# A change to a kernel

A Trainium2 kernel in Tile. Each change is traced through the code before it is run; then its result is given, and at the end why.

## The inputs

From the reference program:

~~~python
kernel_name = 'mk_adj_preln_d2_adj_512_d2737d'
def setup_inputs(seed: int = 0):
    np.random.seed(seed)
    _w = jnp.asarray
    def _rec_inputs():
        import jax
        import jax.numpy as jnp
        _gk = jax.random.key(seed)
        x = 7.22e-05 + 1 * jax.random.normal(jax.random.fold_in(_gk, 1), (64, 256, 512), jnp.float32)
        _a = jax.random.bernoulli(jax.random.fold_in(_gk, 2), 0.03125, (256, 256))
        _af = _a.astype(jnp.float32)
        adj = _af
        return x, adj
    x, adj = _rec_inputs()
    def _L0_gnn_setup():
        import jax, jax.numpy as jnp
        import numpy as np
        B, N, D = (8, 2048, 512)
        key = jax.random.key(seed)
        k1, k2, k3, k4, k5 = jax.random.split(key, 5)
        neuron_states = jax.random.normal(k1, (B, N, D), dtype=jnp.float32)
        adjacency = jax.random.randint(k2, (N, N), 0, 2).astype(jnp.float32)
        scale = 1.0 / np.sqrt(D)
        Wq = jax.random.normal(k3, (D, D), dtype=jnp.float32) * scale
        Wk = jax.random.normal(k4, (D, D), dtype=jnp.float32) * scale
        Wv = jax.random.normal(k5, (D, D), dtype=jnp.float32) * scale
        return {'neuron_states': neuron_states, 'adjacency': adjacency, 'Wq': Wq, 'Wk': Wk, 'Wv': Wv}
    _L0_gnn_all = _L0_gnn_setup()
    _L0_gnn_in = {k: v for k, v in _L0_gnn_all.items() if k in ('Wq', 'Wk', 'Wv', )}
    del _L0_gnn_all
    def _L1_gnn_setup():
        import jax, jax.numpy as jnp
        import numpy as np
        B, N, D, O = (8, 4096, 512, 512)
        key = jax.random.key(seed)
        k1, k2, k3, k4 = jax.random.split(key, 4)
        x = jax.random.normal(k1, (B, N, D), dtype=jnp.float32)
        adj = jax.random.uniform(k2, (N, N), dtype=jnp.float32)
        weight = jax.random.normal(k3, (D, O), dtype=jnp.float32) * 0.02
        bias = jax.random.normal(k4, (O,), dtype=jnp.float32) * 0.02
        return {'x': x, 'adj': adj, 'weight': weight, 'bias': bias}
    _L1_gnn_all = _L1_gnn_setup()
    _L1_gnn_in = {k: v for k, v in _L1_gnn_all.items() if k in ('weight', 'bias', )}
    del _L1_gnn_all
    return {
        "x": x,
        "adj": adj,
        "L0_gnn_Wq": _L0_gnn_in["Wq"],
        "L0_gnn_Wk": _L0_gnn_in["Wk"],
        "L0_gnn_Wv": _L0_gnn_in["Wv"],
        "L1_gnn_weight": _L1_gnn_in["weight"],
        "L1_gnn_bias": _L1_gnn_in["bias"],
    }
~~~

## The kernel

This version passes the check below.

~~~python
from contextlib import ExitStack
import concourse.bass as bass
import concourse.tile as tile
from concourse import mybir
from concourse.bass import ts
from concourse.masks import make_identity
from concourse._compat import with_exitstack
F32 = mybir.dt.float32
F32R = mybir.dt.float32r
I32 = mybir.dt.int32
AF = mybir.ActivationFunctionType
ALU = mybir.AluOpType
EngineType = mybir.EngineType
EPS = 1e-5
@with_exitstack
def kernel_body(
    ctx: ExitStack,
    tc: tile.TileContext,
    x: bass.AP,
    adj: bass.AP,
    wq: bass.AP,
    wk: bass.AP,
    wv: bass.AP,
    weight: bass.AP,
    bias: bass.AP,
    out: bass.AP,
):
    nc = tc.nc
    P = 128
    B, N, D = x.shape
    DC = D // P
    NC = N // P
    NB = 2
    TC = NB * NC
    T = NB * N
    NP = B // NB
    HD = D // 2
    HT_ = T // 2
    HC = DC // 2
    S = 32
    xs = x.rearrange("(i b) (c p) d -> i p b c d", b=NB, p=P)
    outs = out.rearrange("(i b) (c p) d -> i p b c d", b=NB, p=P)
    const = ctx.enter_context(tc.tile_pool(name="const", bufs=1))
    twice = ctx.enter_context(tc.tile_pool(name="twice", bufs=2))
    work = ctx.enter_context(tc.tile_pool(name="work", bufs=1))
    whole = ctx.enter_context(tc.tile_pool(name="whole", bufs=2))
    small = ctx.enter_context(tc.tile_pool(name="small", bufs=3))
    ps_m = ctx.enter_context(tc.tile_pool(name="ps_m", bufs=8, space=bass.MemoryType.PSUM))
    X, H, HL, G, GS, V, R, H2, Y = ({} for _ in range(9))
    ring = [const.tile([P, NB, NC, D], F32, name=f"x_ring{n}") for n in range(5)]
    blocks = const.tile([P, TC, DC, P], F32, name="blocks")
    def load(i):
        X[i] = ring[i % len(ring)]
        nc.sync.dma_start(out=X[i], in_=xs[i])
    wq_sb = work.tile([P, DC, D], F32, tag="g", name="wq_sb")
    wk_sb = work.tile([P, DC, D], F32, tag="v", name="wk_sb")
    wv_sb = work.tile([P, DC, D], F32, tag="yt", name="wv_sb")
    adj_sb = const.tile([P, NC, N], F32, name="adj_sb")
    w_sb = const.tile([P, DC, D], F32, name="w_sb")
    bias_bc = const.tile([P, D], F32, name="bias_bc")
    nc.gpsimd.dma_start(out=adj_sb, in_=adj.rearrange("(c p) n -> p c n", p=P))
    for e in range(DC):
        nc.sync.dma_start(out=wq_sb[:, e], in_=wq[e * P : (e + 1) * P, :])
        nc.scalar.dma_start(out=wk_sb[:, e], in_=wk[e * P : (e + 1) * P, :])
    ident = const.tile([P, P], F32, name="ident")
    make_identity(nc, ident)
    ones = const.tile([P, 1], F32, name="ones")
    nc.gpsimd.memset(ones, 1.0)
    warm = const.tile([P, P], F32, name="warm")
    nc.gpsimd.memset(warm, 0.0)
    load(0)
    nc.sync.dma_start(out=wv_sb, in_=wv.rearrange("(c p) d -> p c d", p=P))
    load(1)
    load(2)
    nc.sync.dma_start(out=w_sb, in_=weight.rearrange("(c p) d -> p c d", p=P))
    load(3)
    load(4)
    nc.gpsimd.dma_start(
        out=bias_bc, in_=bass.AP(tensor=bias.tensor, offset=bias.offset, ap=[[0, P], [1, D]])
    )
    def flat(t):
        return t.rearrange("p b c d -> p (b c) d")
    def right_blocks(w):
        return lambda j, k: w[:, j * HC : (j + 1) * HC, k * HD : (k + 1) * HD]
    def right_operands(b, t):
        sub = nc.vector.tensor_sub
        steps = [
            lambda: sub(t[1], b(1, 1), b(0, 1)),
            lambda: sub(b(0, 1), b(0, 1), b(0, 0)),
            lambda: sub(t[0], b(1, 1), b(0, 1)),
            lambda: sub(t[2], b(1, 0), t[0]),
        ]
        return {1: b(0, 0), 2: b(1, 0), 3: b(1, 1), 4: t[2], 5: b(0, 1), 6: t[0], 7: t[1]}, steps
    def weight_operands(w, name):
        t = const.tile([P, 3, HC, HD], F32, name=f"{name}_t")
        return right_operands(right_blocks(w), [t[:, n] for n in range(3)])
    def run(steps):
        for step in steps:
            step()
    def left_blocks(at):
        return lambda i, j: at[:, j * HC : (j + 1) * HC, i]
    def left_operands(pool, at, tag, i):
        s = pool.tile([P, 3, HC, HT_], F32, tag=tag, name=f"{tag}_{i}")
        a = left_blocks(at)
        v = nc.vector
        steps = [
            lambda: v.tensor_sub(s[:, 0], a(0, 0), a(1, 0)),
            lambda: v.tensor_add(a(1, 0), a(1, 0), a(1, 1)),
            lambda: v.tensor_sub(s[:, 1], a(1, 0), a(0, 0)),
            lambda: v.tensor_sub(s[:, 2], a(0, 1), s[:, 1]),
        ]
        return (
            {1: a(0, 0), 2: a(0, 1), 3: s[:, 2], 4: a(1, 1), 5: a(1, 0), 6: s[:, 1], 7: s[:, 0]},
            steps,
        )
    def winograd(product, take, side={}, early=False):
        bank_a = ps_m.tile([P, 512], F32, tag="pm", name="bank_a")
        bank_c = ps_m.tile([P, 512], F32, tag="pm", name="bank_c")
        bank_b = ps_m.tile([P, 512], F32, tag="pm", name="bank_b")
        order = [
            (bank_a, 1, True, 0, 0, True),
            (bank_c, 5, True, 1, 1, True),
            (bank_a, 6, False, 0, 1, True),
            (bank_c, 3, False, 0, 1, False),
            (bank_a, 7, False, 1, 1, False),
            (bank_b, 2, True, 0, 0, False),
            (bank_a, 4, False, 1, 0, True),
        ]
        if early:
            order.insert(1, order.pop(5))
        for at, (bank, n, start, i, k, first) in enumerate(order):
            product(bank, n, start)
            take(i, k, bank, first)
            for work_item in side.get(at, ()):
                work_item()
    def product_tokens_moving(left, right):
        def product(bank, n, start):
            for e in range(HC):
                for d in range(HC):
                    nc.tensor.matmul(
                        bank[:, e * HT_ : (e + 1) * HT_], right[n][:, d, ts(e, P)], left[n][:, d, :],
                        start=(start and e == 0 and d == 0), stop=(d == HC - 1),
                        skip_group_check=True,
                    )
        return product
    def product_weights_moving(left, right):
        def product(bank, n, start):
            for b in range(NB):
                for d in range(HC):
                    nc.tensor.matmul(
                        bank[:, b * HD : (b + 1) * HD], left[n][:, d, ts(b, P)], right[n][:, d, :],
                        start=(start and b == 0 and d == 0), stop=(d == HC - 1),
                        skip_group_check=True,
                    )
        return product
    def product_of_tokens(left, right):
        def product(bank, n, start):
            for b in range(NB):
                for d in range(HC):
                    nc.tensor.matmul(
                        bank[:, ts(b, P)], right[n][:, d, ts(b, P)], left[n][:, d, ts(b, P)],
                        start=(start and b == 0 and d == 0), stop=(d == HC - 1),
                        skip_group_check=True,
                    )
        return product
    def norm(src):
        st = small.tile([P, TC, 6], F32, tag="st", name="st")
        mv = small.tile([P, TC, 2], F32, tag="mv", name="mv")
        rs = small.tile([P, TC], F32, tag="rs", name="rs")
        nb = small.tile([P, TC], F32, tag="nb", name="nb")
        def chunk(c):
            nc.vector.bn_stats(st[:, c, :], src[:, c, :])
            nc.vector.bn_aggr(mv[:, c, :], st[:, c, :])
        def root():
            nc.vector.tensor_scalar(rs, mv[:, :, 1], 0.0, EPS, op0=ALU.max, op1=ALU.add)
            nc.scalar.activation(rs, rs, AF.Sqrt)
        def end():
            nc.vector.reciprocal(rs, rs)
            nc.vector.scalar_tensor_tensor(nb, mv[:, :, 0], -1.0, rs, op0=ALU.mult, op1=ALU.mult)
        def relu(dst, c):
            nc.scalar.activation(
                dst, src[:, c, :], AF.Relu, bias=nb[:, c : c + 1], scale=rs[:, c : c + 1]
            )
        return [(lambda c=c: chunk(c)) for c in range(TC)], root, end, relu
    def ln0(i):
        if i == 0:
            H[i] = blocks.rearrange("p c d e -> p c (d e)")
        else:
            H[i] = work.tile([P, TC, D], F32, tag="h", name=f"h_{i}")
        h = H[i]
        chunks, root, end, relu = norm(flat(X[i]))
        return chunks, root, end, [(lambda c=c: relu(h[:, c, :], c)) for c in range(TC)]
    def new_ht(i):
        return twice.tile([P, DC, NC, NB * P], F32, tag="ht", name=f"ht_{i}")
    def transposes_by_matmul(i):
        h, ht = H.pop(i), new_ht(i)
        for d in range(DC):
            pt = ps_m.tile([P, T], F32, tag="pm", name="pt")
            for half in range(NC):
                for b in range(NB):
                    nc.tensor.transpose(
                        pt[:, ts(half * NB + b, P)], h[:, b * NC + half, ts(d, P)], ident
                    )
            nc.scalar.copy(ht[:, d].rearrange("p h t -> p (h t)"), pt)
        HL[i], sums = left_operands(twice, ht, "hs", i)
        return sums
    def place_blocks(i):
        h = H.pop(i)
        hv = h.rearrange("p c (d e) -> p c d e", e=P)
        for j in range(P // S):
            for k in range(P // S):
                nc.sync.dma_start(
                    out=blocks[ts(j, S), :, :, ts(k, S)], in_=hv[ts(k, S), :, :, ts(j, S)]
                )
    def transpose_blocks(i):
        ht = new_ht(i)
        by_half = blocks.rearrange("p (b h) d n -> p b h d n", b=NB)
        def step(d, half):
            nc.vector.transpose(
                ht[:, d, half].rearrange("p (b n) -> p b n", b=NB), by_half[:, :, half, d]
            )
        HL[i], sums = left_operands(twice, ht, "hs", i)
        return [(lambda d=d, k=k: step(d, k)) for d in range(DC) for k in range(NC)], sums
    def project_g(i, side={}):
        g = work.tile([P, DC, NC, HT_], F32, tag="g", name=f"g_{i}")
        def take(t, k, bank, first):
            dst = g[:, k * HC : (k + 1) * HC, t, :]
            src = bank.rearrange("p (e t) -> p e t", e=HC)
            if first:
                nc.scalar.copy(dst, src)
            else:
                nc.vector.tensor_add(dst, src, dst)
        winograd(product_tokens_moving(HL[i], m_right), take, side)
        t = work.tile([P, 3, HC, HT_], F32, tag="gt", name=f"gt_{i}")
        G[i], GS[i] = right_operands(
            lambda j, k: g[:, j * HC : (j + 1) * HC, k], [t[:, n] for n in range(3)]
        )
    def project_v(i, side={}, tag="v"):
        V[i] = work.tile([P, NB, NC, D], F32, tag=tag, name=f"v_{i}")
        def take(t, k, bank, first):
            dst = V[i][:, :, t, k * HD : (k + 1) * HD]
            src = bank.rearrange("p (b e) -> p b e", b=NB)
            if first:
                nc.scalar.copy(dst, src)
            else:
                nc.vector.tensor_add(dst, src, dst)
        winograd(product_weights_moving(HL[i], wv_right), take, side)
    def scores(i, side={}):
        left, right = HL.pop(i), G.pop(i)
        rel = work.tile([P, NB, NC, N], F32, tag="rel", name=f"rel_{i}")
        placed = work.tile([P, NB, NC, NC, P], F32, tag="placed", name=f"placed_{i}")
        turned = work.tile([P, NB, NC, NC, P], F32, tag="turned", name=f"turned_{i}")
        square = work.tile([P, N], F32, tag="square", name=f"square_{i}")
        rn = small.tile([P, NB, NC], F32, tag="rn", name="rn")
        R[i] = turned
        def take(t, k, bank, first):
            dst = rel[:, :, k, ts(t, P)]
            src = bank[:, :HT_].rearrange("p (b m) -> p b m", b=NB)
            if first:
                nc.scalar.copy(dst, src)
            else:
                nc.vector.tensor_add(dst, src, dst)
        def mask(k):
            nc.vector.tensor_mul(
                rel[:, :, k], rel[:, :, k], adjt_sb[:, k : k + 1, :].to_broadcast([P, NB, N])
            )
        def square_sum(b, k):
            nc.scalar.activation(square, rel[:, b, k], AF.Square, accum_out=rn[:, b, k : k + 1])
        def root():
            nc.scalar.activation(rn, rn, AF.Sqrt)
        def inverse():
            nc.vector.reciprocal(rn, rn)
        def scale(b, k):
            nc.scalar.activation(rel[:, b, k], rel[:, b, k], AF.Copy, scale=rn[:, b, k : k + 1])
        def place():
            rv = rel.rearrange("p b k (t m) -> p (b k t) m", m=P)
            pv = placed.rearrange("p b k t n -> p (b k t) n")
            for j in range(P // S):
                for k in range(P // S):
                    nc.sync.dma_start(out=pv[ts(j, S), :, ts(k, S)], in_=rv[ts(k, S), :, ts(j, S)])
        def turn(b, k):
            nc.vector.transpose(turned[:, b, :, k], placed[:, b, k])
        def each(f):
            return [(lambda b=b, k=k: f(b, k)) for k in range(NC) for b in range(NB)]
        winograd(product_of_tokens(left, right), take, side)
        return (
            [lambda: mask(0), lambda: mask(1)], each(square_sum), root, inverse, each(scale), place,
            each(turn),
        )
    def attend(i, side={}):
        rel, v, xt = R.pop(i), flat(V.pop(i)), flat(X[i])
        for b in range(NB):
            for n in range(NC):
                c = b * NC + n
                pm = ps_m.tile([P, 512], F32, tag="pm", name="pu")
                for m in range(NC):
                    nc.tensor.matmul(
                        pm[:, :D], rel[:, b, m, n], v[:, b * NC + m, :],
                        start=(m == 0), stop=(m == NC - 1),
                    )
                nc.vector.tensor_add(xt[:, c, :], pm[:, :D], xt[:, c, :])
                run(side.get(c, ()))
    def ln1(i, exact):
        xt = flat(X[i])
        chunks, root, end, relu = norm(xt)
        H2[i] = work.tile([P, 2, TC, D], F32R if exact else F32, tag="h2", name=f"h2_{i}")
        dst, whole_h = H2[i], {}
        if not exact:
            H2[i] = dst[:, 0]
        def relu_bias(c):
            if exact:
                whole_h[c] = whole.tile([P, D], F32, tag="h2c", name="h2c")
            relu(whole_h[c] if exact else dst[:, 0, c, :], c)
            nc.gpsimd.tensor_tensor(xt[:, c, :], xt[:, c, :], bias_bc, ALU.add)
        def upper(c):
            if exact:
                nc.scalar.copy(dst[:, 0, c, :], whole_h[c])
        def lower(c):
            if exact:
                nc.vector.tensor_sub(dst[:, 1, c, :], whole_h[c], dst[:, 0, c, :].bitcast(F32))
        def each(f):
            return [(lambda c=c: f(c)) for c in range(TC)]
        return chunks, root, end, each(relu_bias), each(upper), each(lower)
    def gather(i, exact, side={}):
        h2 = H2.pop(i)
        if exact:
            terms = [(h2[:, s], adjt_r[:, m, :], m) for m in range(NC) for s in range(2)]
        else:
            terms = [(h2, adjt_sb[:, m, :], m) for m in range(NC)]
        y = work.tile([P, DC, NC, NB, P], F32, tag="yt", name=f"yt_{i}")
        for b in range(NB):
            for d0 in range(0, DC, 2):
                pm = ps_m.tile([P, 2, N], F32, tag="pm", name="py")
                for d in range(2):
                    for n, (left, right, m) in enumerate(terms):
                        nc.tensor.matmul(
                            pm[:, d, :], left[:, b * NC + m, ts(d0 + d, P)], right,
                            start=(n == 0), stop=(n == len(terms) - 1),
                        )
                nc.scalar.copy(
                    y[:, d0 : d0 + 2, :, b, :], pm.rearrange("p d (h n) -> p d h n", h=NC)
                )
                run(side.get(b * 2 + d0 // 2, ()))
        Y[i], steps = left_operands(work, y.rearrange("p d h b n -> p d h (b n)"), "ys", i)
        return steps
    def mix(i, side={}, early=False):
        xt = X.pop(i)
        last, taken = i + 1 == NP, set()
        def take(t, k, bank, first):
            block = (slice(None), slice(None), t, slice(k * HD, (k + 1) * HD))
            nc.vector.tensor_add(xt[block], bank.rearrange("p (b e) -> p b e", b=NB), xt[block])
            if last and ((t, k) in taken or (t, k) == (1, 0)):
                nc.sync.dma_start(out=outs[i][block], in_=xt[block])
            taken.add((t, k))
        winograd(product_weights_moving(Y.pop(i), w_right), take, side, early)
        if not last:
            nc.gpsimd.dma_start(out=outs[i], in_=xt)
    def by_slot(*works):
        side = {}
        for work_items in works:
            for n, items in work_items.items():
                side[n] = side.get(n, []) + list(items)
        return side
    def layer_1(parts):
        root, end, relus, uppers, lowers = parts
        return {
            0: [root, end, relus[0], relus[1]],
            1: [uppers[0], uppers[1], lowers[0]],
            2: [relus[2], lowers[1]],
            3: [relus[3], uppers[2], uppers[3]],
            4: [lowers[2]],
            5: [lowers[3]],
        }
    def before_pairs():
        pz = ps_m.tile([P, 512], F32, tag="pm", name="pz")
        for _ in range(14):
            nc.tensor.matmul(pz[:, :P], warm, warm, start=True, stop=True)
        m_left, left_steps = left_operands(
            work, wq_sb.rearrange("p c (h n) -> p c h n", h=NC), "ys", "m"
        )
        wk_t = work.tile([P, 3, HC, HD], F32, tag="gt", name="wk_t")
        m_factors, right_steps = right_operands(right_blocks(wk_sb), [wk_t[:, n] for n in range(3)])
        low = work.tile([P, NC * N], I32, tag="h", name="low")
        stats, root, end, relus = ln0(0)
        def look():
            nc.vector.tensor_single_scalar(
                low, adj_sb.rearrange("p c n -> p (c n)").bitcast(I32), 0xFFF, op=ALU.bitwise_and
            )
            nc.vector.tensor_reduce(low_max, low, axis=mybir.AxisListType.X, op=ALU.max)
            pf = ps_m.tile([P, 512], F32, tag="pm", name="pf")
            nc.tensor.matmul(pf[0:1, 0:1], low_max, ones, start=True, stop=True)
            nc.vector.tensor_copy(low_any, pf[0:1, 0:1])
        def transpose_adj():
            pt = ps_m.tile([P, 512], F32, tag="pm", name="pta")
            for m in range(NC):
                for n in range(NC):
                    nc.tensor.transpose(
                        pt[:, m * N + n * P : m * N + (n + 1) * P], adj_sb[:, n, ts(m, P)], ident
                    )
            nc.scalar.copy(adjt_sb, pt[:, : NC * N].rearrange("p (m n) -> p m n", m=NC))
        def transpose_wv():
            for d in range(DC):
                pt = ps_m.tile([P, 512], F32, tag="pm", name="ptw")
                for e in range(DC):
                    nc.tensor.transpose(pt[:, ts(e, P)], wv_sb[:, e, ts(d, P)], ident)
                nc.scalar.copy(wvt_sb[:, d, :], pt[:, :D])
        def take(t, k, bank, first):
            dst = m_sb[:, t * HC : (t + 1) * HC, k * HD : (k + 1) * HD]
            src = bank.rearrange("p (c e) -> p c e", c=HC)
            if first:
                nc.scalar.copy(dst, src)
            else:
                nc.vector.tensor_add(dst, src, dst)
        run(left_steps[0:2] + right_steps[0:2])
        winograd(product_weights_moving(m_left, m_factors), take, {
            0: [],
            1: [left_steps[2], right_steps[2]],
            2: [left_steps[3], right_steps[3], look, transpose_adj],
            3: stats[0:2],
            4: stats[2:4] + [root],
            5: [end] + relus + m_steps[0:3] + [transpose_wv],
            6: m_steps[3:4],
        }, early=True)
    adjt_sb = const.tile([P, NC, N], F32, name="adjt_sb")
    adjt_r = const.tile([P, NC, N], F32R, name="adjt_r")
    low_max = const.tile([P, 1], F32, name="low_max")
    low_any = const.tile([1, 1], I32, name="low_any")
    m_sb = const.tile([P, DC, D], F32, name="m_sb")
    wvt_sb = const.tile([P, DC, D], F32, name="wvt_sb")
    m_right, m_steps = weight_operands(m_sb, "m")
    wv_right, wv_steps = weight_operands(wvt_sb, "wv")
    w_right, w_steps = weight_operands(w_sb, "w")
    in_order = {EngineType.PE, EngineType.DVE, EngineType.Activation}
    with tc.manual_schedule(engines=in_order):
        before_pairs()
    inexact = nc.values_load(low_any[0:1, 0:1], min_val=0, max_val=P * 0xFFF)
    assert NP > 5
    def pairs(exact):
        with tc.manual_schedule(engines=in_order):
            first_pairs(exact)
            for i in range(1, NP - 3):
                load_next(i)
                steady(i, exact)
            last_pairs(exact)
    def load_next(i):
        if i + 4 < NP:
            load(i + 4)
    def first_pairs(exact):
        sums = transposes_by_matmul(0)
        stats, root, end, relus = ln0(1)
        run(sums)
        project_g(0, {
            0: stats[0:1], 1: stats[1:2], 2: stats[2:4] + [root], 3: [end] + relus,
            4: wv_steps[0:2], 5: wv_steps[2:3], 6: wv_steps[3:4],
        })
        place_blocks(1)
        turned1, sums1 = transpose_blocks(1)
        gs = GS.pop(0)
        stats, root, end, relus = ln0(2)
        project_v(0, {
            0: gs[0:2], 1: gs[2:3] + stats[0:1], 2: gs[3:4] + stats[1:2], 3: stats[2:3],
            4: stats[3:4] + [root], 5: [end], 6: turned1[0:2],
        }, tag="yt")
        masks, squares, norm_root, inverse, scales, place, turns = scores(0, {
            0: turned1[2:4], 1: turned1[4:6], 2: turned1[6:8], 3: relus[0:1] + sums1[0:1],
            4: relus[1:2] + sums1[1:2], 5: relus[2:3], 6: relus[3:4],
        })
        place_blocks(2)
        stats, root, end, relus = ln0(3)
        project_g(1, {
            0: sums1[2:4] + masks[0:1], 1: masks[1:2] + squares[0:2] + stats[0:1],
            2: squares[2:4] + stats[1:2], 3: [norm_root] + stats[2:3],
            4: [inverse] + scales + [place] + stats[3:4] + [root], 5: [end] + w_steps[0:1],
            6: w_steps[1:4],
        })
        gs = GS.pop(1)
        turned2, sums2 = transpose_blocks(2)
        project_v(1, {
            0: gs[0:2], 1: gs[2:3] + turned2[0:2], 2: gs[3:4] + turned2[2:4], 3: turned2[4:6],
            4: turned2[6:8], 5: turns[0:2] + relus[0:2], 6: turns[2:4] + relus[2:4],
        })
        place_blocks(3)
        masks, squares, norm_root, inverse, scales, place, turns = scores(1, {
            0: sums2[0:1], 1: sums2[1:2], 2: sums2[2:3], 6: sums2[3:4],
        })
        stats, *parts = ln1(0, exact)
        attend(0, {c: [stats[c]] for c in range(TC)})
        turned3, sums3 = transpose_blocks(3)
        project_g(2, by_slot(layer_1(parts), {
            0: masks[0:1], 1: masks[1:2], 2: squares, 3: [norm_root], 4: [inverse] + scales + [place],
            5: turned3[0:2], 6: turned3[2:6],
        }))
        if exact:
            nc.vector.tensor_copy(adjt_r, adjt_sb)
        y_steps = gather(0, exact, {0: turned3[6:8], 1: sums3[0:2], 2: sums3[2:3], 3: sums3[3:4]})
        stats, root, end, relus = ln0(4)
        mix(0, {
            0: y_steps[0:2], 1: y_steps[2:4], 2: stats[0:1], 3: stats[1:2], 4: stats[2:3],
            5: stats[3:4] + [root] + turns[0:2], 6: [end] + turns[2:4] + relus,
        }, early=True)
        place_blocks(4)
    def steady(i, exact):
        stats, root, end, relus, uppers, lowers = ln1(i, exact)
        gs = GS.pop(i + 1)
        attend(i, {c: [stats[c]] for c in range(TC)})
        project_v(i + 1, {
            0: [root, gs[0], end, relus[0], relus[1]],
            1: [uppers[0], uppers[1], gs[1], lowers[0]],
            2: [relus[2], lowers[1]],
            3: [relus[3], uppers[2], uppers[3], gs[2]],
            4: [lowers[2]],
            5: [lowers[3], gs[3]],
        })
        masks, squares, norm_root, inverse, scales, place, turns = scores(i + 1)
        turned, sums = transpose_blocks(i + 3)
        y_steps = gather(i, exact, {
            0: masks + turned[0:1],
            1: squares[0:2] + turned[1:3],
            2: squares[2:4] + turned[3:5],
            3: [norm_root, inverse] + turned[5:8],
        })
        project_g(i + 2, {
            0: scales + [place] + y_steps[0:1],
            1: y_steps[1:3],
            2: y_steps[3:4] + sums[0:1],
            3: sums[1:2],
            4: sums[2:3],
            5: sums[3:4],
        })
        if i + 4 < NP:
            stats, root, end, relus = ln0(i + 4)
            mix(i, {n: [stats[n]] for n in range(TC)} | {4: [root], 5: [end] + turns + relus})
            place_blocks(i + 4)
        else:
            mix(i, {5: turns})
    def last_pairs(exact):
        a, b, c = NP - 3, NP - 2, NP - 1
        stats, *parts = ln1(a, exact)
        gs = GS.pop(b)
        attend(a, {n: [stats[n]] for n in range(TC)})
        project_v(b, by_slot({0: gs[0:1], 1: gs[1:2], 3: gs[2:3], 5: gs[3:4]}, layer_1(parts)))
        masks, squares, norm_root, inverse, scales, place, turns = scores(b)
        y_steps = gather(a, exact, {
            0: masks, 1: squares[0:2], 2: squares[2:4], 3: [norm_root, inverse],
        })
        project_g(c, {0: scales + [place] + y_steps[0:1], 1: y_steps[1:3], 2: y_steps[3:4]})
        gs = GS.pop(c)
        project_v(c, {
            0: gs[0:1], 1: gs[1:2], 2: gs[2:3], 3: gs[3:4], 5: turns[0:2], 6: turns[2:4],
        }, tag="h")
        masks, squares, norm_root, inverse, scales, place, turns = scores(c)
        stats, *parts = ln1(b, exact)
        attend(b, by_slot({n: [stats[n]] for n in range(TC)}, {
            1: masks[0:1], 2: masks[1:2] + squares[0:2], 3: squares[2:4],
        }))
        mix(a, by_slot({0: [norm_root, inverse]}, layer_1(parts), {1: scales + [place]}))
        y_steps = gather(b, exact, {2: turns[0:2], 3: turns[2:4]})
        stats, *parts = ln1(c, exact)
        attend(c, {n: [stats[n], y_steps[n]] for n in range(TC)})
        mix(b, layer_1(parts))
        y_steps = gather(c, exact)
        mix(c, {0: y_steps[0:2], 1: y_steps[2:4]}, early=True)
    first = dict(X), H[0]
    with tc.If(inexact < 1) as either:
        pairs(True)
    X.update(first[0])
    H[0] = first[1]
    with either.Else():
        pairs(False)
_INS = ["x", "adj", "L0_gnn_Wq", "L0_gnn_Wk", "L0_gnn_Wv", "L1_gnn_weight", "L1_gnn_bias"]
_OUTS = [((64, 256, 512), "float32")]
def kernel(**inputs):
    import numpy as _np
    import concourse.bacc as _bacc
    import concourse.tile as _tile
    from concourse import mybir as _mybir
    from concourse.bass_utils import run_bass_kernel_spmd as _run
    nc = _bacc.Bacc("TRN2", target_bir_lowering=False, num_devices=1)
    arrays, args = {}, []
    for name in _INS:
        a = _np.ascontiguousarray(inputs[name])
        arrays[f"in_{name}_dram"] = a
        args.append(nc.dram_tensor(f"in_{name}_dram", a.shape, _mybir.dt.from_np(a.dtype), kind="ExternalInput").ap())
    for i, (shape, dtype) in enumerate(_OUTS):
        dt = _mybir.dt.from_np(_np.dtype(dtype))
        args.append(nc.dram_tensor(f"out_{i}_dram", shape, dt, kind="ExternalOutput").ap())
    with _tile.TileContext(nc) as tc:
        kernel_body(tc, *args)
    r = _run(nc, [arrays], core_ids=[0])
    got = tuple(r.results[0][f"out_{i}_dram"] for i in range(len(_OUTS)))
    return got[0]
~~~

## The check

Each version is built for the chip and then run in the instruction-level simulator with its race detector on. The run must end, and the outputs must be finite and agree with the reference within bounds. A version can fail by a data race, a semaphore race, a deadlock, NaN or inf, wrong values, a read of memory that it has not written, or a refusal by the build. The simulator fills memory that was never written with NaN and refuses most reads of bytes that still belong to an earlier tile. Tile gives a tile its slot at its first write; tiles of one tag take their slots in the order in which the code first writes them, while other ready work may be reordered; a deadlock over slots is found when the kernel is built.

## Change 1, to the kernel above

~~~diff
--- before.py
+++ after.py
@@ -49,48 +49,47 @@
     X, H, HL, G, GS, V, R, H2, Y = ({} for _ in range(9))
     ring = [const.tile([P, NB, NC, D], F32, name=f"x_ring{n}") for n in range(5)]
     blocks = const.tile([P, TC, DC, P], F32, name="blocks")
-    def load(i):
+    def load(i, queue=nc.sync):
         X[i] = ring[i % len(ring)]
-        nc.sync.dma_start(out=X[i], in_=xs[i])
+        queue.dma_start(out=X[i], in_=xs[i])
     wq_sb = work.tile([P, DC, D], F32, tag="g", name="wq_sb")
     wk_sb = work.tile([P, DC, D], F32, tag="v", name="wk_sb")
     wv_sb = work.tile([P, DC, D], F32, tag="yt", name="wv_sb")
     adj_sb = const.tile([P, NC, N], F32, name="adj_sb")
     w_sb = const.tile([P, DC, D], F32, name="w_sb")
     bias_bc = const.tile([P, D], F32, name="bias_bc")
-    nc.gpsimd.dma_start(out=adj_sb, in_=adj.rearrange("(c p) n -> p c n", p=P))
+    nc.scalar.dma_start(out=adj_sb, in_=adj.rearrange("(c p) n -> p c n", p=P))
     for e in range(DC):
         nc.sync.dma_start(out=wq_sb[:, e], in_=wq[e * P : (e + 1) * P, :])
         nc.scalar.dma_start(out=wk_sb[:, e], in_=wk[e * P : (e + 1) * P, :])
-    ident = const.tile([P, P], F32, name="ident")
-    make_identity(nc, ident)
+    load(0)
     ones = const.tile([P, 1], F32, name="ones")
     nc.gpsimd.memset(ones, 1.0)
     warm = const.tile([P, P], F32, name="warm")
     nc.gpsimd.memset(warm, 0.0)
-    load(0)
-    nc.sync.dma_start(out=wv_sb, in_=wv.rearrange("(c p) d -> p c d", p=P))
-    load(1)
-    load(2)
-    nc.sync.dma_start(out=w_sb, in_=weight.rearrange("(c p) d -> p c d", p=P))
-    load(3)
-    load(4)
-    nc.gpsimd.dma_start(
-        out=bias_bc, in_=bass.AP(tensor=bias.tensor, offset=bias.offset, ap=[[0, P], [1, D]])
-    )
+    ident = const.tile([P, P], F32, name="ident")
+    make_identity(nc, ident)
+    def load_wv():
+        nc.scalar.dma_start(out=wv_sb, in_=wv.rearrange("(c p) d -> p c d", p=P))
+    def load_w_and_bias():
+        nc.scalar.dma_start(out=w_sb, in_=weight.rearrange("(c p) d -> p c d", p=P))
+        nc.scalar.dma_start(
+            out=bias_bc, in_=bass.AP(tensor=bias.tensor, offset=bias.offset, ap=[[0, P], [1, D]])
+        )
     def flat(t):
         return t.rearrange("p b c d -> p (b c) d")
     def right_blocks(w):
         return lambda j, k: w[:, j * HC : (j + 1) * HC, k * HD : (k + 1) * HD]
     def right_operands(b, t):
         sub = nc.vector.tensor_sub
+        diff = t[3] if len(t) > 3 else b(0, 1)
         steps = [
             lambda: sub(t[1], b(1, 1), b(0, 1)),
-            lambda: sub(b(0, 1), b(0, 1), b(0, 0)),
-            lambda: sub(t[0], b(1, 1), b(0, 1)),
+            lambda: sub(diff, b(0, 1), b(0, 0)),
+            lambda: sub(t[0], b(1, 1), diff),
             lambda: sub(t[2], b(1, 0), t[0]),
         ]
-        return {1: b(0, 0), 2: b(1, 0), 3: b(1, 1), 4: t[2], 5: b(0, 1), 6: t[0], 7: t[1]}, steps
+        return {1: b(0, 0), 2: b(1, 0), 3: b(1, 1), 4: t[2], 5: diff, 6: t[0], 7: t[1]}, steps
     def weight_operands(w, name):
         t = const.tile([P, 3, HC, HD], F32, name=f"{name}_t")
         return right_operands(right_blocks(w), [t[:, n] for n in range(3)])
@@ -245,7 +244,7 @@
             else:
                 nc.vector.tensor_add(dst, src, dst)
         winograd(product_weights_moving(HL[i], wv_right), take, side)
-    def scores(i, side={}):
+    def scores(i, side={}, by_matmul=False):
         left, right = HL.pop(i), G.pop(i)
         rel = work.tile([P, NB, NC, N], F32, tag="rel", name=f"rel_{i}")
         placed = work.tile([P, NB, NC, NC, P], F32, tag="placed", name=f"placed_{i}")
@@ -282,7 +281,19 @@
             nc.vector.transpose(turned[:, b, :, k], placed[:, b, k])
         def each(f):
             return [(lambda b=b, k=k: f(b, k)) for k in range(NC) for b in range(NB)]
+        def turn_at_once():
+            for b in range(NB):
+                pt = ps_m.tile([P, T], F32, tag="pm", name="pr")
+                for t in range(NC):
+                    for k in range(NC):
+                        nc.tensor.transpose(
+                            pt[:, ts(t * NC + k, P)], rel[:, b, k, ts(t, P)], ident
+                        )
+                nc.scalar.copy(turned[:, b].rearrange("p t k n -> p (t k n)"), pt)
         winograd(product_of_tokens(left, right), take, side)
+        if by_matmul:
+            masks = [lambda: mask(0), lambda: mask(1)]
+            return masks, each(square_sum), root, inverse, each(scale), turn_at_once
         return (
             [lambda: mask(0), lambda: mask(1)], each(square_sum), root, inverse, each(scale), place,
             each(turn),
@@ -372,15 +383,17 @@
             5: [lowers[3]],
         }
     def before_pairs():
+        root_table = small.tile([P, 1], F32, tag="rt", name="root_table")
+        nc.scalar.activation(root_table, ones, AF.Sqrt)
         pz = ps_m.tile([P, 512], F32, tag="pm", name="pz")
-        for _ in range(14):
+        for _ in range(8):
             nc.tensor.matmul(pz[:, :P], warm, warm, start=True, stop=True)
         m_left, left_steps = left_operands(
             work, wq_sb.rearrange("p c (h n) -> p c h n", h=NC), "ys", "m"
         )
-        wk_t = work.tile([P, 3, HC, HD], F32, tag="gt", name="wk_t")
-        m_factors, right_steps = right_operands(right_blocks(wk_sb), [wk_t[:, n] for n in range(3)])
-        low = work.tile([P, NC * N], I32, tag="h", name="low")
+        wk_t = work.tile([P, 4, HC, HD], F32, tag="h", name="wk_t")
+        m_factors, right_steps = right_operands(right_blocks(wk_sb), [wk_t[:, n] for n in range(4)])
+        low = work.tile([P, NC * N], I32, tag="rel", name="low")
         stats, root, end, relus = ln0(0)
         def look():
             nc.vector.tensor_single_scalar(
@@ -403,7 +416,10 @@
                 pt = ps_m.tile([P, 512], F32, tag="pm", name="ptw")
                 for e in range(DC):
                     nc.tensor.transpose(pt[:, ts(e, P)], wv_sb[:, e, ts(d, P)], ident)
-                nc.scalar.copy(wvt_sb[:, d, :], pt[:, :D])
+                if d < HC:
+                    nc.scalar.copy(wvt_sb[:, d, :], pt[:, :D])
+                else:
+                    nc.vector.tensor_copy(wvt_sb[:, d, :], pt[:, :D])
         def take(t, k, bank, first):
             dst = m_sb[:, t * HC : (t + 1) * HC, k * HD : (k + 1) * HD]
             src = bank.rearrange("p (c e) -> p c e", c=HC)
@@ -411,14 +427,16 @@
                 nc.scalar.copy(dst, src)
             else:
                 nc.vector.tensor_add(dst, src, dst)
-        run(left_steps[0:2] + right_steps[0:2])
+        look()
+        transpose_adj()
+        run([right_steps[1], left_steps[0], left_steps[1]])
         winograd(product_weights_moving(m_left, m_factors), take, {
-            0: [],
+            0: [load_wv],
             1: [left_steps[2], right_steps[2]],
-            2: [left_steps[3], right_steps[3], look, transpose_adj],
-            3: stats[0:2],
-            4: stats[2:4] + [root],
-            5: [end] + relus + m_steps[0:3] + [transpose_wv],
+            2: stats[0:2] + [lambda: load(1, nc.scalar)],
+            3: [left_steps[3]] + stats[2:4] + [root, right_steps[0], lambda: load(2, nc.scalar)],
+            4: [transpose_wv, end] + relus + [right_steps[3]],
+            5: m_steps[0:3],
             6: m_steps[3:4],
         }, early=True)
     adjt_sb = const.tile([P, NC, N], F32, name="adjt_sb")
@@ -450,7 +468,9 @@
         stats, root, end, relus = ln0(1)
         run(sums)
         project_g(0, {
-            0: stats[0:1], 1: stats[1:2], 2: stats[2:4] + [root], 3: [end] + relus,
+            0: stats[0:1] + [lambda: load(3, nc.scalar)],
+            1: stats[1:2] + [lambda: load(4, nc.scalar)],
+            2: stats[2:4] + [root, load_w_and_bias], 3: [end] + relus,
             4: wv_steps[0:2], 5: wv_steps[2:3], 6: wv_steps[3:4],
         })
         place_blocks(1)
@@ -476,28 +496,30 @@
         gs = GS.pop(1)
         turned2, sums2 = transpose_blocks(2)
         project_v(1, {
-            0: gs[0:2], 1: gs[2:3] + turned2[0:2], 2: gs[3:4] + turned2[2:4], 3: turned2[4:6],
-            4: turned2[6:8], 5: turns[0:2] + relus[0:2], 6: turns[2:4] + relus[2:4],
+            0: gs[0:2], 1: gs[2:3] + turned2[0:2], 2: gs[3:4] + turned2[2:4] + relus[0:2],
+            3: turned2[4:6] + relus[2:4], 4: turned2[6:8], 5: turns[0:2], 6: turns[2:4],
         })
         place_blocks(3)
         masks, squares, norm_root, inverse, scales, place, turns = scores(1, {
             0: sums2[0:1], 1: sums2[1:2], 2: sums2[2:3], 6: sums2[3:4],
         })
         stats, *parts = ln1(0, exact)
-        attend(0, {c: [stats[c]] for c in range(TC)})
+        attend(0, by_slot({c: [stats[c]] for c in range(TC)}, {
+            0: masks[0:1], 1: masks[1:2] + squares[0:2], 2: squares[2:4] + [norm_root],
+        }))
         turned3, sums3 = transpose_blocks(3)
-        project_g(2, by_slot(layer_1(parts), {
-            0: masks[0:1], 1: masks[1:2], 2: squares, 3: [norm_root], 4: [inverse] + scales + [place],
-            5: turned3[0:2], 6: turned3[2:6],
-        }))
         if exact:
             nc.vector.tensor_copy(adjt_r, adjt_sb)
-        y_steps = gather(0, exact, {0: turned3[6:8], 1: sums3[0:2], 2: sums3[2:3], 3: sums3[3:4]})
+        project_g(2, by_slot(layer_1(parts), {
+            1: [inverse], 3: scales + [place], 4: turned3[0:1], 5: turned3[1:2], 6: turned3[2:4],
+        }))
+        y_steps = gather(0, exact, {0: turned3[4:6], 1: turned3[6:7], 2: turned3[7:8]})
+        run(y_steps[0:2])
         stats, root, end, relus = ln0(4)
         mix(0, {
-            0: y_steps[0:2], 1: y_steps[2:4], 2: stats[0:1], 3: stats[1:2], 4: stats[2:3],
-            5: stats[3:4] + [root] + turns[0:2], 6: [end] + turns[2:4] + relus,
-        }, early=True)
+            0: y_steps[2:3], 1: y_steps[3:4] + stats[0:1], 2: stats[1:2], 3: stats[2:3],
+            4: stats[3:4] + [root], 5: [end] + turns + relus, 6: sums3,
+        })
         place_blocks(4)
     def steady(i, exact):
         stats, root, end, relus, uppers, lowers = ln1(i, exact)
@@ -548,18 +570,20 @@
         project_v(c, {
             0: gs[0:1], 1: gs[1:2], 2: gs[2:3], 3: gs[3:4], 5: turns[0:2], 6: turns[2:4],
         }, tag="h")
-        masks, squares, norm_root, inverse, scales, place, turns = scores(c)
+        masks, squares, norm_root, inverse, scales, turn_at_once = scores(c, by_matmul=True)
         stats, *parts = ln1(b, exact)
         attend(b, by_slot({n: [stats[n]] for n in range(TC)}, {
             1: masks[0:1], 2: masks[1:2] + squares[0:2], 3: squares[2:4],
         }))
-        mix(a, by_slot({0: [norm_root, inverse]}, layer_1(parts), {1: scales + [place]}))
-        y_steps = gather(b, exact, {2: turns[0:2], 3: turns[2:4]})
+        mix(a, by_slot({0: [norm_root, inverse]}, layer_1(parts), {1: scales}))
+        turn_at_once()
+        y_steps = gather(b, exact)
         stats, *parts = ln1(c, exact)
         attend(c, {n: [stats[n], y_steps[n]] for n in range(TC)})
         mix(b, layer_1(parts))
         y_steps = gather(c, exact)
-        mix(c, {0: y_steps[0:2], 1: y_steps[2:4]}, early=True)
+        run(y_steps[0:2])
+        mix(c, {0: y_steps[2:4]})
     first = dict(X), H[0]
     with tc.If(inexact < 1) as either:
         pairs(True)
~~~

### Trace

1. Hunks in order.
   - `load` gains a `queue` argument. `adj_sb` moves to the scalar queue. `ident` is built after the memsets. `wv_sb`, `w_sb`, `bias_bc` and x loads 1 to 4 become deferred calls on the scalar queue.
   - `right_operands` takes an optional fourth temporary `diff`.
   - `scores` gains `by_matmul` with `turn_at_once` (PSUM tag `pm`, tile `turned`).
   - `before_pairs` gains `root_table` (tag `rt`) and has 8 warm matmuls. `wk_t` moves to tag `h` with 4 parts, and `low` to tag `rel`. Half of the wv copies go to VectorE and the side slots are reordered.
   - `first_pairs` adds loads to `project_g(0)` and moves relus, masks, squares, `turned3`, `sums3`, `adjt_r` and `y_steps`. `mix(0)` is no longer early.
   - `last_pairs` uses `turn_at_once`, and `mix(c)` is no longer early.

2. Does the deferred `load` leave `X` short? `before_pairs` calls `load(1, nc.scalar)` in slot 2 and `load(2, nc.scalar)` in slot 3, so `first = dict(X), H[0]` holds keys 0, 1, 2. `first_pairs` calls `ln0(1)` (key 1), then `project_g(0)` loads 3 and 4 in slots 0 and 1. `ln0(2)`, `ln0(3)` and `ln0(4)` all come after that call. In the Else branch `X.update(first[0])` brings back 0 to 2, and 3 and 4 are loaded again by that branch. No key is missing and each ring buffer is written in the branch that reads it.

3. `w_sb` and `bias_bc` are now first written inside the If, and again in the Else. Is w read earlier? `w_steps` run in `project_g(1)` slots 5 and 6; `load_w_and_bias` runs in `project_g(0)` slot 2. `bias_bc` is read in `relu_bias` of `ln1(0)`, run in `project_g(2)`. A const tile first written in both branches has a like case in `wv_t`, written by `wv_steps` in `project_g(0)` of each branch, and only one branch executes. Both readers follow their writers in the traced order, so tracked dependencies carry the waits.

4. Winograd in `before_pairs`, early. `order.insert(1, order.pop(5))` gives products 1, 2, 5, 6, 3, 7, 4.
   - Before it: `right_steps[1]` (diff = b01 − b00), `left_steps[0]` (s0 = a00 − a10), `left_steps[1]` (a10 += a11).
   - At 2, product 5 reads a10 and `diff`: ready. At 3, product 6 reads s1 and t0, written in slot 1 by `left_steps[2]` and `right_steps[2]` (b11 − diff).
   - At 4, product 3 reads s2, from `left_steps[3]` in slot 3. At 5, product 7 reads s0 and t1; `right_steps[0]` is in slot 3.
   - At 6, product 4 reads a11 and t2; `right_steps[3]` is in slot 4.
   Running `right_steps[0]` after `right_steps[1]` would be wrong if b01 had been overwritten; with four parts `diff` is `t[3]`, so b01 is intact. For the weights, `len(t)` is 3 and the old in-place order 0, 1, 2, 3 holds.
   - `m_steps[0:3]` in slot 5 need (0,0), (0,1), (1,1), final after the take at 5; `m_steps[3]` needs (1,0), taken at 6.

5. Statistics there: chunks 0 and 1 in slot 2, 2 and 3 then `root` in slot 3, `end` then relus in slot 4. `root` reads all four chunks after they are written. Is there a cycle in slot 4? TensorE transposes wv; ScalarE and VectorE each evacuate two banks; then `end` on VectorE, relus on ScalarE, `right_steps[3]` on VectorE. TensorE needs that last one only at index 6, after its transposes. The wv DMA carries no wait for data. No cycle forms.

6. PSUM slots of `pm` in that block, in first-write order: pz 0, pf 1, pta 2, bank_a 3, bank_b 4, bank_c 5, ptw 6, 7, then 0 and 1. Slots 0 and 1 held pz and pf, finished before the winograd. VectorE may read a PSUM bank for the new copy, and each ptw is its own bank, so it does not share with bank_a or bank_c.

7. Tags. `wk_t` is 4·2·256·4 = 8192 bytes, equal to `h_1`, whose first write is in `project_g(0)` slot 3, after product 4 has read `wk_t`. `low` (2048 bytes) fits tag `rel` (4096); `rel_0` follows its reader. `wv_sb` then `v_0` keep their order in `yt`. SBUF total: const 101472, twice 28672, work 74752, whole 4096, small 672 plus 96 for `rt`, together 209760 bytes. The Trainium skill's SBUF page gives about 208 KiB usable, so it fits with about 3,000 bytes spare. `root_table` reads `ones`, set by a tracked memset.

8. Moves in `first_pairs`. Relus of `ln0(3)` go to `project_v(1)` slots 2 and 3; their `end` ran in `project_g(1)` slot 5, and `h_2` is drained by `place_blocks(2)`, which the `turned2` steps already await. In `attend(0)`, mask 0 in slot 0, mask 1 and squares for k = 0 in slot 1, squares for k = 1 and `norm_root` in slot 2; then `inverse` and `scales + [place]` in `project_g(2)` slots 1 and 3. Rows are complete before each use.

9. `turned3` pieces: 1, 1, 2, then 2, 1, 1: eight in all. `ht_3` takes the buffer of `ht_1`, last read in `scores(1)`. `sums3` run in `mix(0)` slot 6, before `project_g(3)` in `steady(1)`. `turns` in slot 5 precede `attend(1)`; `placed_1` was filled in `project_g(2)`. `turned_0` was last read in `attend(0)`.

10. `mix(0)` in plain order 1, 5, 6, 3, 7, 2, 4: steps 0 and 1 run first, step 2 in slot 0 (product 6 at 2), step 3 in slot 1 (product 3 at 3). `mix(c)` puts both in slot 0. Are all output blocks of `mix(c)` stored? Takes go (0,0), (1,1), (0,1), (0,1), (1,1), (0,0), (1,0); stores fire on the second (0,1), (1,1), (0,0) and on (1,0). All four, each after its last add.

11. `turn_at_once`: does the layout agree? The old path wrote `turned[:, b, t, k]` as the transpose of `rel[:, b, k, ts(t, P)]`. The new one puts that transpose at column block `t * NC + k` and copies as `p t k n`, the same place. The tile is 512 fp32, one bank, fp32 in and out. Scales run in `mix(a)` slot 1, inverse in slot 0, the call after `mix(a)`. `turned_b` was last read in `attend(b)`; `attend(c)` comes later. `placed` for c is declared but never written or read, so it takes no slot by the stated first-write rule. What the builder does with an untouched tile is not printed.

12. Weighing: the operand orders, tags, space and branch state close. The riskiest new access is the late `right_steps[0]` reading b01, closed by `diff = t[3] if len(t) > 3 else b(0, 1)`. A pass is expected.

Verdict before the run: it passes the check (chance of passing: 87 in 100).

### Result

The version passed the check.

## Why change 1 passed

A near version read memory that it had not written, or went out of bounds:

~~~text
RuntimeError: Attempt to read data for sbuf tensor ys_m_126 (id: 31) accessed memory that's uninitialized
~~~

From that version to this one:

~~~diff
--- before.py
+++ after.py
@@ -435,6 +435,6 @@
             1: [left_steps[2], right_steps[2]],
             2: stats[0:2] + [lambda: load(1, nc.scalar)],
-            3: stats[2:4] + [root, right_steps[0], lambda: load(2, nc.scalar)],
-            4: [transpose_wv, end] + relus + [left_steps[3], right_steps[3]],
+            3: [left_steps[3]] + stats[2:4] + [root, right_steps[0], lambda: load(2, nc.scalar)],
+            4: [transpose_wv, end] + relus + [right_steps[3]],
             5: m_steps[0:3],
             6: m_steps[3:4],
~~~

The easiest place to break is the side work in the `before_pairs` winograd. `early=True` makes the product order 1, 2, 5, 6, 3, 7, 4, and `winograd` runs `side.get(at, ())` only after that position's product and take.

Product 3, at position 4, reads `3: s[:, 2]`, whose only writer is `left_steps[3]`: `v.tensor_sub(s[:, 2], a(0, 1), s[:, 1])`. Here it stands in slot 3, `[left_steps[3]] + stats[2:4] + ...`, so the write precedes the read in the code, and `s[:, 1]` was written in slot 1.

The near version had it in slot 4, after product 3's matmuls. With no earlier writer, no dependency could hold those matmuls back, and the `manual_schedule` engines keep the written order. The message names `ys_m_126`, the tile that `left_operands(work, ..., "ys", "m")` makes. It names no instruction pair; product 3 as the reader is likely, and it is the only read that this move puts ahead of its write.

The deciding rule comes from the code: a step in slot n serves only products after position n. The message confirms the uninitialized read. The kernel before the change ran the step in slot 2, which protected it there.

On a chip. No chip run of this version is shown, and a pass in the simulator leaves that open.

The trace in hindsight. Step 4 decided it: "At 4, product 3 reads s2, from `left_steps[3]` in slot 3" is the exact fact the near version broke. The end of step 2 is too wide: ring buffers 0 to 2 are loaded before the branches, by `load(0)` and in `before_pairs`, and only 3 and 4 get their first load in the branch that reads them. The product order, the space total of 209760 bytes with about 3,000 spare, the eight `turned3` pieces and the four stores of `mix(c)` all recount correctly. Step 12 named the late `right_steps[0]` as the riskiest access; that hazard is real and closed by `diff`, but the near run failed on the step-3 left sum, which step 4 had also closed. Step 11 left open how the builder treats the unused `placed` tile of the last pair; the pass settles that it builds.

To carry over. When deferred operand steps are moved between slots of a reordered product sequence, list for each product the step that writes each operand, and check that its slot number is lower than the product's position, since a slot runs after its own product.
